# A change to a kernel

A Trainium2 kernel in raw Bass for eight cores. Each change is traced through the code before it is run; then its result is given, and at the end why.

## The inputs

From the reference program:

~~~python
kernel_name = 'mk_conv_preact_d1_conv_nchw384_be76ce'
_drawn_inputs = setup_inputs
def setup_inputs(seed: int = 0):
    np.random.seed(seed)
    _w = jnp.asarray
    def _rec_inputs():
        import jax
        import jax.numpy as jnp
        _gk = jax.random.key(seed)
        x = -4.65e-05 + 0.9999 * jax.random.normal(jax.random.fold_in(_gk, 1), (2, 384, 256, 256), jnp.float32)
        return x
    x = _rec_inputs()
    def _L0_conv_setup():
        import jax, jax.numpy as jnp
        import numpy as np
        B, DIM, H, W = (2, 384, 256, 256)
        HID = DIM * 1
        P = 8
        key = jax.random.key(seed)
        k0, k1, k2, k3, k4 = jax.random.split(key, 5)
        x = jax.random.normal(k0, (B, DIM, H, W), jnp.float32)
        fft_filter = jax.random.normal(k1, (HID, P, P // 2 + 1), jnp.float32)
        w_in = jax.random.normal(k2, (HID, DIM), jnp.float32) * (1.0 / np.sqrt(DIM))
        w_dw = jax.random.normal(k3, (HID, 1, 3, 3), jnp.float32) * (1.0 / 3.0)
        w_out = jax.random.normal(k4, (DIM, HID // 2), jnp.float32) * (1.0 / np.sqrt(HID // 2))
        return {'x': x, 'fft_filter': fft_filter, 'w_in': w_in, 'w_dw': w_dw, 'w_out': w_out}
    _L0_conv_all = _L0_conv_setup()
    _L0_conv_in = {k: v for k, v in _L0_conv_all.items() if k in ('fft_filter', 'w_in', 'w_dw', 'w_out', )}
    del _L0_conv_all
    return {
        "x": x,
        "L0_conv_fft_filter": _L0_conv_in["fft_filter"],
        "L0_conv_w_in": _L0_conv_in["w_in"],
        "L0_conv_w_dw": _L0_conv_in["w_dw"],
        "L0_conv_w_out": _L0_conv_in["w_out"],
    }
def setup_inputs(seed=0):
    import zlib
    import numpy as np
    out = dict(_drawn_inputs(seed))
    spreads = {}
    factors = {}
    for name, (base, spread) in spreads.items():
        noise = np.random.default_rng([zlib.crc32(name.encode()), seed]).standard_normal(out[name].shape)
        drawn = base * np.exp(spread * noise) if base else spread * noise
        out[name] = jnp.asarray(drawn.astype(out[name].dtype))
    for name, factor in factors.items():
        out[name] = (out[name] * factor).astype(out[name].dtype)
    return out
~~~

## The kernel

This version passes the check below. Parts that the changes do not touch are left out, as marked.

~~~python
from contextlib import ExitStack
import concourse.bass as bass
from concourse import mybir
F32 = mybir.dt.float32
F32R = mybir.dt.float32r
ALU = mybir.AluOpType
ACT = mybir.ActivationFunctionType
P = 128
EDGE = 8
NB, CH, H, W = 2, 384, 256, 256
CORES = 8
SIDE = H // 2
KT = CH // P
GROUPS = 32
CPG = CH // GROUPS
EPS = 1e-5
SR = 2 * EDGE
OWN = SIDE // SR
STRIPS = OWN + 1
TW = SIDE + 2
NPAIR = 4
PARTS = SIDE // (NPAIR * EDGE)
GROUPS_X = OWN * PARTS + 2
PC = NPAIR * EDGE
MOST = NPAIR + 1
UNIT = 2
XRING = 6
STRIP_PAIRS = PARTS * NPAIR + 1
PAIRS = OWN * STRIP_PAIRS + 2 * NPAIR + 1
UNITS = -(-PAIRS // UNIT)
# ... lines 31 to 48 stand in the diff
    first = g // PARTS * STRIP_PAIRS + g % PARTS * NPAIR
    return range(first, first + NPAIR + has_more(g)) if g < GROUPS_X else range(0)
def part_of(n):
    S, q = n // STRIP_PAIRS, n % STRIP_PAIRS
    p = min(q // NPAIR, (1 if S == OWN else PARTS - 1))
    return S * PARTS + p, q - p * NPAIR
FIRST_COLS = 3 * PC // 2
WINDOWS = ([(0, 1, SR - 1, 0, FIRST_COLS), (0, 1, SR - 1, FIRST_COLS, SIDE - FIRST_COLS)]
           + [(S, 0, SR, 0, SIDE) for S in range(1, OWN - 1)]
           + [(OWN - 1, 0, SR // 2, 0, SIDE), (OWN - 1, SR // 2, SR // 2, 0, SIDE), (OWN, 0, 1, 0, SIDE)])
# ... lines 59 to 96 left out
def bank_jobs(S, p):
# ... lines 98 to 101 left out
    few = len(pairs_of(g + 1)) < NPAIR
# ... lines 103 to 109 left out
def tensor_share(S, p, i):
    work, until = 0, 0
    for v in range(PARTS):
        pairs = pairs_of(S * PARTS + v + 1)
# ... lines 114 to 123 left out
    use, n = {}, 0
    for S in range(NW + 1):
# ... lines 126 to 142 left out
def dma_before(w):
    return sum(v < w for v in DMA_WINDOWS)
# ... lines 145 to 149 left out
    if tile == 1 and w in TENSOR_WINDOWS:
        return 0
    return (9 if tile == vector_first(w) else 8) - len(dma_taps(tile, w))
def centers_before(tile, w):
# ... lines 154 to 175 stand in the diff
        wi_lo = sb("wi_lo", [P, KT, CH], F32R)
        wo1_hi = sb("wo1_hi", [P, CH], F32R)
        wo1_lo = sb("wo1_lo", [P, CH], F32R)
        wo2_hi = sb("wo2_hi", [P, CH], F32R)
        wo2_lo = sb("wo2_lo", [P, CH], F32R)
        minus_one = sb("minus_one", [P, P], F32R)
        fil = sb("fil", [P, CH])
        dft_s = sb("dft_s", [P, P])
        dftt_s = sb("dftt_s", [P, P])
        taps = sb("taps", [P, KT, 10])
        beta = sb("beta", [P, KT])
# ... lines 187 to 205 stand in the diff
        gs = sem("gs")
        gp = sem("gp")
        ga = sem("ga")
        filter_made = sem("filter_made")
        fil_ready = sem("fil_ready")
        wi_split = sem("wi_split")
        wo_split = sem("wo_split")
        diag_ready = sem("diag_ready")
# ... lines 214 to 216 left out
        xt_in = [sem(f"xt_in{r}") for r in range(XRING)]
        b_done = sem("b_done")
        bx_ready = sem("bx_ready")
        rest_done = sem("rest_done")
        lo_ready = sem("lo_ready")
        a_done = sem("a_done")
# ... lines 223 to 240 left out
        stored = [sem(f"stored{m}") for m in range(KT)]
        late_res_in = [sem(f"late_res_in{m}") for m in range(KT)]
        late_x_in = sem("late_x_in")
        late_stored = sem("late_stored")
# ... lines 245 to 250 stand in the diff
            strip, r0, nr, c0, cols = WINDOWS[w]
            dst = acc[:, k, r0:r0 + nr, c0:c0 + cols]
            centers, by_dmas, others = [], [], []
            for di in (-1, 0, 1):
                for dj in (-1, 0, 1):
                    if k == 1 and w in TENSOR_WINDOWS:
                        continue
                    op = (dst, t_buf[:, strip % 2, k, r0 + 1 + di:r0 + 1 + di + nr, c0 + 1 + dj:c0 + 1 + dj + cols],
                          taps[:, k, (di + 1) * 3 + dj + 1:(di + 1) * 3 + dj + 2])
# ... lines 260 to 264 left out
        def tmp_of(w, k, i):
            return tmp[:, SUM_IN[k] if i == 0 else 1 - SUM_IN[k], area(w)[0]]
        def gelu2(w):
            rows, cols = area(w)
# ... lines 269 to 274 left out
        def y_of(w, m):
            if w == NW - 1:
                return y_last[:, m:m + 1]
            rows, cols = area(w)
            if w == NW - 2:
                return tmp[:, m // 2, SR // 2 * (m % 2):SR // 2 * (m % 2 + 1)]
            return y[:, m, rows, cols]
        def own(x, w, m):
            first, cols = win_strip(w) * SR - 1 + win_first(w), area(w)[1]
            return x[m, :, first:first + win_rows(w), cols]
        def bank(use):
            return ps[:, F_BANKS + M_BANKS + use % O_BANKS]
        def dft_bank(n):
            return ps[:, n % F_BANKS, 0:CH]
        def mix_bank(n):
            return ps[:, F_BANKS + n % M_BANKS, 0:CH]
        def t_bank(S, p, k):
            cols = PC if S < OWN else 2 * PC
            rows = SR if S < OWN else 1
            return bank(USE["t", S, p, k])[:, 0:rows * cols].rearrange("p (r c) -> p r c", c=cols)
# ... lines 295 to 309 stand in the diff
                if u >= XRING:
                    sp.wait_ge(b_done, (u - XRING + 1) * UNIT)
                pairs = min(UNIT, PAIRS - u * UNIT)
                sp.dma_start(xt[:, u % XRING, 0:pairs].rearrange("p q c -> p (q c)"), x_px[u, :, 0:pairs * CH]
                             ).then_inc(xt_in[u % XRING], 16)
            def store(w, m):
                if not 0 <= w < NW:
                    return
                if w >= NW - 2:
                    sp.wait_ge(emptied, USE["y", w, m, len(chunks(w)) - 1] + 1)
                elif w == NW - 3:
                    sp.wait_ge(late_res_in[m], 16)
                else:
                    sp.wait_ge(res_in[m], (w + 1) * 16)
                sp.dma_start(own(out, w, m), y_of(w, m)).then_inc(stored[m] if w < NW - 3 else late_stored, 16)
            def load_late_x():
                sp.wait_ge(gelu_ready, (NW - 3) * 2)
                sp.wait_ge(b_done, PAIRS)
                for w in (NW - 2, NW - 1):
# ... lines 329 to 349 stand in the diff
                    while u < UNITS and pairs and (u - XRING + 1) * UNIT <= pairs[-1] + 1 + AHEAD:
                        load(u)
                        u += 1
                    if p < 2:
# ... lines 354 to 360 left out
            for m in range(KT):
                sp.wait_ge(stored[m], (NW - 3) * 16)
            sp.wait_ge(late_stored, 3 * KT * 16)
        @block.gpsimd
        def _(pool):
            nc.gpsimd.memset(wo2_lo[0:P - LO].bitcast(F32), 0.0).then_inc(wo2_padded, 1)
            pool.wait_ge(stat_ready, KT)
# ... lines 368 to 377 left out
            def fence():
                fences[0] += 1
                pool.wait_ge(pool_step, fences[0])
                nc.gpsimd.tensor_tensor(pool_s[:, 1:2], pool_s[:, 0:1], pool_s[:, 0:1], ALU.add).then_inc(pool_step, 1)
            def add_pair(w, k):
# ... lines 383 to 386 left out
                pool.dma_start(tmp_of(w, k, 0), tmp_of(w, k, 1), accum_op=ALU.add).then_inc(pair_in[k], 16)
            def add_taps(w, k):
# ... lines 389 to 393 left out
                pool.dma_start(acc[:, k, *area(w)], tmp_of(w, k, 0), accum_op=ALU.add).then_inc(tap_in[k], 16)
# ... lines 395 to 403 left out
        def _(pe):
            pe.wait_ge(set_in, 176)
            nc.tensor.matmul(ps[:, 7, 0:CH], sel_s, filt_s, start=True, stop=True).then_inc(filter_made, 1)
# ... lines 407 to 410 left out
            def mean_share(bank):
                pe.wait_ge(gs, 13)
                for k in range(KT):
                    for c in range(KT):
                        mm = nc.tensor.matmul(ps[:, bank, k:k + 1], wi[:, c, k * P:(k + 1) * P], gst[:, 11:12],
                                              start=(c == 0), stop=(c == KT - 1))
                mm.then_inc(gp, 1)
            def forward(n):
                if n >= PAIRS:
                    return
                u, q = divmod(n, UNIT)
                if q == 0:
                    pe.wait_ge(xt_in[u % XRING], (u // XRING + 1) * 16)
                wait(pe, lo_ready, n - F_BANKS + 1)
                for k in range(KT):
                    mm = nc.tensor.matmul(dft_bank(n)[:, k * P:(k + 1) * P],
                                          xt[:, u % XRING, q, k * P:(k + 1) * P], dft_s[:],
                                          start=(k == 0), stop=(k == KT - 1))
                mm.then_inc(b_done, 1)
            def rest(n):
                if n >= PAIRS or n in LOW_BY_VECTOR:
                    return
# ... lines 433 to 446 stand in the diff
                    nc.tensor.matmul(mix_bank(n), hi, wi_lo[:, k], start=False, stop=False)
# ... lines 448 to 456 stand in the diff
                pairs = pairs_of(g)
                if k == 0:
                    pe.wait_ge(tf_ready, pairs[-1] + 1)
                    if g == 0:
                        pe.wait_ge(beta_ready, 1)
                        pe.wait_ge(fil_ready, 1)
                use = USE["t", S, p, k]
                wait(pe, emptied, use - O_BANKS + 1)
                for q in range(NPAIR):
                    o = t_bank(S, p, k)
                    if S == OWN:
                        o = o[:, 0, q * 2 * EDGE:(q + 1) * 2 * EDGE].rearrange("p (a c) -> p a c", a=2)
                        px = by_patch[:, :, 0]
                    else:
                        o = o[:, :, q * EDGE:(q + 1) * EDGE]
                        px = dftt_s[:]
                    mm = nc.tensor.matmul(o, tf[:, pairs[q] % TFRING, k * P:(k + 1) * P], px,
                                          start=True, stop=True)
                mm.then_inc(d_done, 1)
            def inverse_right(S):
                use = USE["right", S]
                pairs = pairs_of(min((S + 1) * PARTS, GROUPS_X) - 1)
                wait(pe, emptied, use - O_BANKS + 1)
# ... lines 480 to 486 left out
            def outward(w, m, n):
# ... lines 488 to 491 left out
                wait(pe, emptied, use - O_BANKS + 1)
# ... lines 493 to 498 left out
                nc.tensor.matmul(o, wo1_lo[:, mw], g1_hi[:, r0:r1, cols], start=False, stop=False)
                nc.tensor.matmul(o, wo1_hi[:, mw], g1_lo[:, r0:r1, cols], start=False, stop=False)
                nc.tensor.matmul(o, wo2_hi[:, mw], g2[:, r0:r1, cols], start=False, stop=False)
                nc.tensor.matmul(o, wo2_lo[:, mw], g2[:, r0:r1, cols],
# ... lines 503 to 505 left out
            def sum_taps(w):
# ... lines 507 to 509 left out
                for n, (r0, r1) in enumerate(chunks(w)):
                    use = USE["taps", w, n]
                    wait(pe, emptied, use - O_BANKS + 1)
                    o = bank(use).rearrange("p (r c) -> p r c", c=SIDE)
                    for tap in range(9):
                        di, dj = tap // 3, tap % 3
                        mm = nc.tensor.matmul(o, tap_diag(tap),
# ... lines 517 to 526 stand in the diff
                through_mixing(n)
            mean_share(6)
            pe.wait_ge(wo_split, 4)
            pe.wait_ge(wo2_padded, 1)
            for S in range(NW + 1):
                for p in range(PARTS):
                    pairs = pairs_of(S * PARTS + p + 1)
                    for i, jobs in enumerate(bank_jobs(S, p)):
                        if i < len(pairs):
                            through_mixing(pairs[i])
# ... lines 537 to 539 left out
                        sum_taps(SUMMED_AFTER[S, p])
        @block.scalar
        def _(act):
            def evacuate_forward(n):
# ... lines 544 to 558 stand in the diff
                    act.wait_ge(tap[k], taps_before(k, w + 1))
                    if k == 2:
                        act.wait_ge(g_ready, w * 2 + 1)
            def evacuate_inverse(S, p, k):
                done = KT * (S * PARTS + p) + S
                rows, cols = (1, 2 * PC) if S == OWN else (SR, PC)
# ... lines 565 to 567 left out
                nc.scalar.activation(t_buf[:, S % 2, k, 2:2 + rows, 1 + p * cols:1 + (p + 1) * cols],
                                     t_bank(S, p, k), ACT.Identity, bias=beta[:, k:k + 1]).then_inc(emptied, 1)
            def evacuate_right(S):
                act.wait_ge(d_done, KT * min((S + 1) * PARTS, GROUPS_X) + S + 1)
                rows = 1 if S == OWN else SR
                for k in range(KT):
                    last = nc.scalar.activation(t_buf[:, S % 2, k, 2:2 + rows, TW - 1],
                                                bank(USE["right", S])[:, k * SR:k * SR + rows],
                                                ACT.Identity, bias=beta[:, k:k + 1])
                last.then_inc(emptied, 1)
            def evacuate_out(w, m, n):
                if w >= NW - 2:
                    return
# ... lines 581 to 586 stand in the diff
                nc.scalar.activation(dst, bank(USE["y", w, m, n])[:, 0:(r1 - r0) * c
                                                                  ].rearrange("p (r c) -> p r c", c=c),
                                     ACT.Identity).then_inc(emptied, 1)
            def evacuate(name, *which):
                {"t": evacuate_inverse, "right": evacuate_right, "y": evacuate_out}[name](*which)
            def halo(S, k):
# ... lines 593 to 596 left out
                nc.scalar.activation(t_buf[:, S % 2, k, 0:2], t_buf[:, (S - 1) % 2, k, SR:SR + 2],
                                     ACT.Identity).then_inc(halo_ready, 1)
            def make_diag():
                act.wait_ge(b_done, PAIRS)
                for n in range(9):
                    nc.scalar.activation(tap_diag(n), minus_one[:].bitcast(F32), ACT.Copy,
                                         scale=taps[:, 1, n:n + 1]).then_inc(diag_made, 1)
            def evacuate_taps(w, n):
# ... lines 605 to 608 left out
                nc.scalar.activation(acc[:, 1, r0:r1], bank(USE["taps", w, n]).rearrange("p (r c) -> p r c", c=SIDE),
                                     ACT.Copy, scale=-1.0).then_inc(emptied, 1)
            def center(w, k, h):
                if not 0 <= w < NW:
                    return
                if h == 0:
# ... lines 615 to 620 stand in the diff
                    ins = nc.scalar.activation(dst[:, rows], src[:, rows], ACT.Copy, scale=weight)
                if h == 1:
                    ins.then_inc(center_ready[k], 1)
            def product(w, k, i, h):
                if not dma_taps(k, w):
                    return
                if h == 0:
                    if (k, i) == (2, 0):
                        act.wait_ge(emptied, t_there(w))
                        wait(act, halo_ready, win_strip(w) * KT)
                        wait(act, pair_in[0], dma_before(w) * 16)
                    elif k == 2:
                        wait(act, tap_in[0], dma_before(w) * 16)
                    else:
                        act.wait_ge((pair_in if i == 0 else tap_in)[2], dma_before(w + 1) * 16)
                _, src, weight = dw_ops(w, k)[1][i]
                rows = half_rows(w, h)
                ins = nc.scalar.activation(tmp_of(w, k, i)[:, rows], src[:, rows], ACT.Copy, scale=weight)
                if h == 1:
                    ins.then_inc(tmp_ready, 1)
            def gelu(w, k, h):
# ... lines 642 to 648 left out
                src = (acc[:, 0] if k == 0 else acc[0:LO, 2])[:, *area(w)]
                dst = src if k == 0 else gelu2(w)
                rows = half_rows(w, h)
                if rows.stop > rows.start:
                    ins = nc.scalar.activation(dst[:, rows], src[:, rows], ACT.Gelu)
                if h == 1:
                    ins.then_inc(gelu_ready, 1)
            def leading_part(w, k, h):
                if not 0 <= w < NW:
                    return
# ... lines 659 to 664 stand in the diff
                if rows.stop > rows.start:
# ... lines 666 to 681 stand in the diff
                def halves(task, *which):
                    return [lambda h=h: task(*which, h) for h in range(2)]
                def whole(task, *which):
                    return [lambda: task(*which)]
# ... lines 686 to 734 left out
                        (c0, [], m[2][:1], m[2][1:], []),
                        (m[3], c1, g2nd[:1], g2nd[1:], []),
                        (h0 + h1, h2, l2, g0[:1], g0[1:]),
                    )
# ... lines 739 to 781 stand in the diff
                done[0] += 1
                ins.then_inc(gs, 1)
                dve.wait_ge(gs, done[0])
            v = [gst[:, n:n + 1] for n in range(12)]
            link(nc.vector.tensor_reduce(v[0], mv[:, :, 0], mybir.AxisListType.X, ALU.add))
            dve.wait_ge(gp, 1)
            link(nc.vector.tensor_scalar(v[9], ps[:, 4, 0:1], -1.0, None, ALU.mult))
            link(nc.vector.tensor_scalar(off[:, 0], mv[:, :, 0], v[9], None, ALU.add))
            link(nc.vector.tensor_tensor(off[:, 1], off[:, 0], off[:, 0], ALU.mult))
            link(nc.vector.tensor_tensor(off[:, 2], off[:, 1], mv[:, :, 1], ALU.add))
            link(nc.vector.tensor_reduce(v[3], off[:, 2], mybir.AxisListType.X, ALU.add))
            dve.wait_ge(gp, 2)
            link(nc.vector.tensor_scalar(v[4], ps[:, 5, 0:1], EPS, None, ALU.add))
            dve.wait_ge(ga, 1)
            link(nc.vector.reciprocal(v[6], v[5]))
            link(nc.vector.tensor_tensor(v[7], v[6], v[6], ALU.mult))
            link(nc.vector.tensor_tensor(v[8], v[7], v[4], ALU.mult))
            link(nc.vector.tensor_scalar(v[7], v[8], -0.5, 1.5, ALU.mult, ALU.add))
            link(nc.vector.tensor_tensor(v[10], v[6], v[7], ALU.mult))
            for k in range(KT):
                nc.vector.tensor_scalar(wi_hi[:, k], wi[:, k], v[10], None, ALU.mult).then_inc(wi_split, 1)
                dve.wait_ge(wi_split, 2 * k + 1)
                nc.vector.scalar_tensor_tensor(wi_lo[:, k], wi[:, k], v[10], wi_hi[:, k].bitcast(F32),
                                               ALU.mult, ALU.subtract).then_inc(wi_split, 1)
            link(nc.vector.tensor_tensor(v[11], v[9], v[10], ALU.mult))
            dve.wait_ge(zeroed, 2)
            dve.wait_ge(fil_ready, 1)
            def filtered(n):
                dve.wait_ge(a_done, n + 1)
# ... lines 811 to 813 left out
                nc.vector.tensor_tensor(tf[:, n % TFRING], mix_bank(n), fil[:], ALU.mult).then_inc(tf_ready, 1)
                low_part(n + AHEAD)
            def low_part(n):
                if n not in LOW_BY_VECTOR:
                    return
                dve.wait_ge(bx_ready, n + 1)
                if n == LOW_BY_VECTOR.start:
                    dve.wait_ge(lo_ready, n)
                wait(dve, a_done, n - BXRING + 1)
                nc.vector.tensor_tensor(bx_lo[:, n % BXRING], dft_bank(n), bx_hi[:, n % BXRING].bitcast(F32),
                                        ALU.subtract).then_inc(lo_ready, 1)
            def window(w):
                def first(k, op):
                    dst, src, weight = op
# ... lines 828 to 833 stand in the diff
                    if n == 0 and k != vector_first(w):
                        dve.wait_ge(center_ready[k], centers_before(k, w + 1))
                    wait(dve, tap[k], taps_before(k, w) + n)
                    nc.vector.scalar_tensor_tensor(dst, src, weight, dst, ALU.mult, ALU.add).then_inc(tap[k], 1)
                def product(k):
                    second = 2 if w in TENSOR_WINDOWS else 0
                    dve.wait_ge(gelu_ready, w * 2 + (2 if k == second else 1))
                    if k == 0:
                        if w in TENSOR_WINDOWS:
                            dve.wait_ge(emptied, USE["taps", w, len(chunks(w)) - 1] + 1)
# ... lines 844 to 846 left out
                        nc.vector.tensor_tensor(a, a, acc[:, 0, *area(w)], ALU.mult).then_inc(g_ready, 1)
                    else:
                        a = acc[P - LO:P, 2, *area(w)]
                        nc.vector.tensor_tensor(a, a, gelu2(w), ALU.mult).then_inc(g_ready, 1)
# ... lines 851 to 869 left out
            def rest_of_g(w, k):
                dve.wait_ge(g1_ready if k == 1 else g2_ready, w * 2 + 1)
                wait(dve, w_done, products_before(there_before(w)))
                if k == 1:
                    nc.vector.tensor_tensor(g1_lo[:, *area(w)], acc[:, 1, *area(w)],
                                            g1_hi[:, *area(w)].bitcast(F32), ALU.subtract).then_inc(g1_ready, 1)
                else:
                    nc.vector.tensor_tensor(g2[0:LO, *area(w)], acc[P - LO:P, 2, *area(w)],
                                            g2[P - LO:P, *area(w)].bitcast(F32), ALU.subtract).then_inc(g2_ready, 1)
            def plus_x(w, i):
# ... lines 880 to 887 left out
                nc.vector.tensor_tensor(y_rows, bank(use)[:, 0:(r1 - r0) * SIDE].rearrange("p (r c) -> p r c", c=SIDE),
                                        y_rows, ALU.add).then_inc(emptied, 1)
# ... lines 890 to 892 left out
            nc.vector.tensor_tensor(beta[:], ps[:, 6, 0:KT], taps[:, :, 9], ALU.mult).then_inc(beta_ready, 1)
            for S in range(NW + 1):
# ... lines 895 to 907 left out
                elif w == NW - 1:
                    ops = last_taps[6:7] + rests[:1] + last_taps[7:9] + rests[1:]
                    left = last_taps[9:] + last_products
# ... lines 911 to 927 left out
                at = 0
                for p in range(PARTS):
                    pairs = pairs_of(S * PARTS + p + 1)
                    for i in range(len(pairs) + 1):
# ... lines 932 to 938 left out
                        at = until
                        if i < len(pairs):
                            filtered(pairs[i])
def _constants(np):
    rows = np.arange(EDGE)
# ... lines 944 to 963 left out
    dft = np.zeros((2, EDGE, EDGE, 2, n))
    for patch in range(2):
        dft[patch, :, :, patch, :] = basis.transpose(1, 2, 0)
    dft = dft.reshape(P, P).astype(np.float32)
    entries = np.stack(entries).reshape(n, -1)
    select = np.concatenate([entries, entries]).T.astype(np.float32)
    group = np.arange(P) // (CPG // KT)
    group_mean = ((group[:, None] == group[None, :]) / CPG).astype(np.float32)
    return {"dft": dft, "dft_t": dft.T, "select": select, "group_mean": group_mean,
            "diag": -np.eye(P, dtype=np.float32)}
def kernel(x, L0_conv_fft_filter, L0_conv_w_in, L0_conv_w_dw, L0_conv_w_out):
    import numpy as np
    import concourse.bacc as bacc
    from concourse.bass_utils import run_bass_kernel_spmd as run
    order = np.concatenate([np.arange(P), HID2 + np.arange(P), np.arange(P, HID2), HID2 + np.arange(P, HID2)])
    inner = np.arange(CH).reshape(P, KT).T.reshape(-1)
    x = np.asarray(x)
    w_in, w_dw, w_out = np.asarray(L0_conv_w_in), np.asarray(L0_conv_w_dw), np.asarray(L0_conv_w_out)
    fft = np.asarray(L0_conv_fft_filter)
    shared = {"w_in": w_in[order].T[inner], "w_out": w_out.T, **_constants(np)}
    shared = {k: np.ascontiguousarray(v) for k, v in shared.items()}
# ... lines 985 to 996 stand in the diff
            px = np.zeros((UNITS, P, UNIT, CH), np.float32)
            for g in range(GROUPS_X):
                S, p = g // PARTS, g % PARTS
                for q in range(NPAIR + has_more(g)):
                    if S < OWN:
                        pair = patches[2 * S:2 * S + 2, p * NPAIR + q]
                    else:
                        pair = patches[n - 1, 2 * (p * NPAIR + q):2 * (p * NPAIR + q) + 2]
# ... lines 1005 to 1018 stand in the diff
    out = nc.dram_tensor("out", (KT, P, SIDE, SIDE), F32, kind="ExternalOutput").ap()
    conv_kernel(nc, *args, out)
    r = run(nc, [{f"in_{n}": m[n] for n in names} for m in maps], core_ids=list(range(CORES)))
    images = []
    for b in range(NB):
        quarters = []
        for c in range(CORES // NB):
            turn = slice(None, None, -1 if c // 2 else 1), slice(None, None, -1 if c % 2 else 1)
            quarters.append(r.results[b * (CORES // NB) + c]["out"].reshape(CH, SIDE, SIDE)[(slice(None), *turn)])
        images.append(np.concatenate([np.concatenate(quarters[:2], axis=2), np.concatenate(quarters[2:], axis=2)],
                                     axis=1))
    return np.stack(images)
~~~

## The check

Each version is built for the chip and then run in the instruction-level simulator with its race detector on. The run must end, and the outputs must be finite and agree with the reference within bounds. A version can fail by a data race, a semaphore race, a deadlock, NaN or inf, wrong values, a read of memory that it has not written, or a refusal by the build. The simulator fills memory that was never written with NaN and refuses most reads of bytes that still belong to an earlier tile.

## Change 1, to the kernel above

~~~diff
--- before.py
+++ after.py
@@ -31,18 +31,33 @@
 AHEAD = 3
 BXRING = AHEAD + 2
 TFRING = 2 * NPAIR + 1
-LOW_BY_VECTOR = range(AHEAD, 2 * STRIP_PAIRS + NPAIR)
+STASH = 24
+KEPT = STASH - 2
+PRE = STASH + AHEAD
+LOW_BY_VECTOR = range(PRE, 2 * STRIP_PAIRS + NPAIR)
 def rests_before(n):
     return n - len(range(LOW_BY_VECTOR.start, min(max(n, LOW_BY_VECTOR.start), LOW_BY_VECTOR.stop)))
 F_BANKS, M_BANKS, O_BANKS = 3, 2, 3
 EARLY = 16
 BN = 512
 CHUNK = 2048
-NCHUNK = H * W // CHUNK
+LEFT = H * W - STASH * P
+HEAD = LEFT % CHUNK
+SIZES = [HEAD] + LEFT // CHUNK * [CHUNK]
+NCHUNK = len(SIZES)
 IN_PIECES = KT * NCHUNK - 2
 RING = 6
+SMALL_FROM, UNITS_FROM, SPLITS_AT = 2, 6, 12
+ENTRIES = 1 + LEFT // BN
+MERGED = 22
 HID2 = CH // 2
 LO = HID2 - P
+def stash_unit_chunk(u):
+    return UNITS_FROM + 3 * u // 2
+def stash_pairs_at(n):
+    return [p for p in range(STASH) if stash_unit_chunk(p // UNIT) + 7 + p % UNIT == n]
+def entries_before(c):
+    return 1 + sum(SIZES[:c]) // BN
 def has_more(g):
     return g % PARTS == PARTS - 1 or g == GROUPS_X - 1
 def pairs_of(g):
@@ -154,22 +169,24 @@
     return sum(tile != vector_first(v) and not (tile == 1 and v in TENSOR_WINDOWS) for v in range(w))
 def taps_before(tile, w):
     return sum(vector_taps(tile, v) for v in range(w))
-def conv_kernel(nc, x_all, x_px, x_own, w_in, w_out, w_dw, filt, dft, dft_t, select, group_mean, diag, out):
+def conv_kernel(nc, x_head, x_all, x_px, x_own, w_in, w_out, w_dw, filt, dft, dft_t, select, group_mean, diag, out):
     with ExitStack() as ctx:
         def sb(name, shape, dt=F32):
             return ctx.enter_context(nc.sbuf_tensor(name, shape, dt))
         def sem(name):
             return ctx.enter_context(nc.semaphore(name))
         t_buf = sb("t_buf", [P, 2, KT, SR + 2, TW])
+        with nc.sbuf_tensor("kept", [P, KEPT, 2, CH], F32R) as kept:
+            pass
         acc = sb("acc", [P, KT, SR, SIDE])
+        g1_hi = sb("g1_hi", [P, SR, SIDE], F32R)
+        g1_lo = sb("g1_lo", [P, SR, SIDE], F32R)
+        g2 = sb("g2", [P, SR, SIDE], F32R)
         y = sb("y", [P, KT, SR, SIDE])
         xt = sb("xt", [P, XRING, UNIT, CH])
         bx_hi = sb("bx_hi", [P, BXRING, CH], F32R)
         bx_lo = sb("bx_lo", [P, BXRING, CH], F32R)
         tmp = sb("tmp", [P, TMPS, SR, SIDE])
-        g1_hi = sb("g1_hi", [P, SR, SIDE], F32R)
-        g1_lo = sb("g1_lo", [P, SR, SIDE], F32R)
-        g2 = sb("g2", [P, SR, SIDE], F32R)
         pool_s = sb("pool_s", [P, 2])
         tf = sb("tf", [P, TFRING, CH])
         wi_hi = sb("wi_hi", [P, KT, CH], F32R)
@@ -187,19 +204,27 @@
         mv = sb("mv", [P, KT, 2])
         off = sb("off", [P, 3, KT])
         gst = sb("gst", [P, 12])
-        gmean_s = tmp[:, 0].rearrange("p a b -> p (a b)")[:, 0:P]
+        tmp0 = tmp[:, 0].rearrange("p a b -> p (a b)")
+        gmean_s = tmp0[:, 0:P]
+        sel_s = tmp0[0:40, P:2 * P]
+        filt_s = tmp0[0:40, 2 * P:2 * P + CH]
+        diag_s = tmp0[:, 2 * P + CH:3 * P + CH]
+        wo_raw = tmp0[:, 3 * P + CH:3 * P + 3 * CH].rearrange("p (k c) -> p k c", k=2)
         wi = tmp[:, 1].rearrange("p a b -> p (a b)")[:, 0:KT * CH].rearrange("p (k c) -> p k c", k=KT)
         ring = t_buf[:].rearrange("p a k r c -> p (a k r c)")[:, 0:RING * CHUNK].rearrange("p (n c) -> p n c", n=RING)
-        y0 = y[:, 0].rearrange("p a b -> p (a b)")
-        y1 = y[:, 1].rearrange("p a b -> p (a b)")
-        bnst = y0[:, 0:NCHUNK * (CHUNK // BN) * 6]
-        sel_s = y1[0:40, 0:P]
-        filt_s = y1[0:40, P:P + CH]
-        diag_s = y1[:, P + CH:2 * P + CH]
-        wo_raw = y1[:, 2 * (P + CH):2 * (P + CH) + 2 * CH].rearrange("p (k c) -> p k c", k=2)
+        y2 = y[:, 2].rearrange("p a b -> p (a b)")
+        bnst = y2[:, 512:512 + ENTRIES * 6]
+        ac_st = y2[:, 1280:1280 + KT * STASH * 6].rearrange("p (k c) -> p k c", k=KT)
+        dcs = y2[:, 1728:1728 + KT * STASH * 2].rearrange("p (k n a) -> p k n a", k=KT, a=2)
+        few = [y2[:, 1888 + n:1889 + n] for n in range(16)]
+        few_mv, few_st = y2[:, 1888:1892], y2[:, 1892:1898]
+        acc_free, g_free, y_free = 8, 16, KEPT
         ps = ctx.enter_context(nc.psum_tensor("ps", [P, 8, 512], F32))
         set_in = sem("set_in")
         chunk_in = [sem(f"chunk_in{r}") for r in range(RING)]
+        few_made = sem("few_made")
+        ac_done = sem("ac_done")
+        merged = sem("merged")
         piece_in = [[sem(f"piece_in{n}_{i}") for i in range(CHUNK // BN)] for n in range(KT * NCHUNK - IN_PIECES)]
         chunk_used = sem("chunk_used")
         stat_ready = sem("stat_ready")
@@ -245,6 +270,10 @@
         def wait(eng, s, value):
             if value > 0:
                 eng.wait_ge(s, value)
+        def hi_of(n):
+            return kept[:, n, 0] if n < KEPT else bx_hi[:, n % BXRING]
+        def lo_of(n):
+            return kept[:, n, 1] if n < KEPT else bx_lo[:, n % BXRING]
         def t_whole(S):
             return USE["right", S] + 1
         def dw_ops(w, k):
@@ -295,15 +324,14 @@
         block = ctx.enter_context(nc.Block())
         @block.sync
         def _(sp):
-            for dst, src in ((wi[:], w_in.rearrange("(k p) o -> p k o", p=P)),
-                             (gmean_s, group_mean),
-                             (wo_raw[:, 0], w_out[0:P]),
-                             (wo_raw[0:LO, 1], w_out[P:HID2]),
-                             (wo_raw[P - LO:P, 1], w_out[P:HID2]),
-                             (diag_s, diag),
-                             (dft_s[:], dft), (dftt_s[:], dft_t), (sel_s, select), (filt_s, filt),
-                             (taps[:], w_dw.rearrange("(k p) o -> p k o", p=P))):
-                sp.dma_start(dst, src).then_inc(set_in, 16)
+            small = ((dft_s[:], dft), (diag_s, diag), (sel_s, select), (filt_s, filt),
+                     (wo_raw[:, 0], w_out[0:P]),
+                     (wo_raw[0:LO, 1], w_out[P:HID2]),
+                     (wo_raw[P - LO:P, 1], w_out[P:HID2]),
+                     (dftt_s[:], dft_t),
+                     (taps[:], w_dw.rearrange("(k p) o -> p k o", p=P)),
+                     (gmean_s, group_mean),
+                     (wi[:], w_in.rearrange("(k p) o -> p k o", p=P)))
             def load(u):
                 if u >= UNITS:
                     return
@@ -329,21 +357,29 @@
                     for m in range(KT):
                         sp.dma_start(y_of(w, m), own(x_own, w, m)).then_inc(late_x_in, 16)
             for n in range(KT * NCHUNK):
+                at = 2 * (n - SMALL_FROM)
+                for dst, src in small[max(at, 0):max(at + 2, 0)]:
+                    sp.dma_start(dst, src).then_inc(set_in, 16)
+                for u in range(STASH // UNIT):
+                    if n == stash_unit_chunk(u):
+                        load(u)
                 if n == KT * NCHUNK - EARLY:
-                    for u in range(2):
+                    for u in range(STASH // UNIT, STASH // UNIT + 2):
                         load(u)
                 wait(sp, chunk_used, n - RING + 1)
                 if n < IN_PIECES:
-                    sp.dma_start(ring[:, n % RING],
-                                 x_all[n // NCHUNK, n % NCHUNK]).then_inc(chunk_in[n % RING], 16)
+                    k, c = n // NCHUNK, n % NCHUNK
+                    sp.dma_start(ring[:, n % RING, 0:SIZES[c]], x_all[k, c - 1] if c else x_head[k]
+                                 ).then_inc(chunk_in[n % RING], 16)
                     continue
                 for i in range(CHUNK // BN):
                     piece = slice(i * BN, (i + 1) * BN)
-                    sp.dma_start(ring[:, n % RING, piece], x_all[n // NCHUNK, n % NCHUNK, :, piece]
+                    sp.dma_start(ring[:, n % RING, piece], x_all[n // NCHUNK, n % NCHUNK - 1, :, piece]
                                  ).then_inc(piece_in[n - IN_PIECES][i], 16)
-            for u in range(2, XRING):
+            u = STASH // UNIT + 2
+            while (u - XRING + 1) * UNIT <= PRE:
                 load(u)
-            u = XRING
+                u += 1
             for S in range(NW + 1):
                 for p in range(PARTS):
                     pairs = pairs_of(S * PARTS + p + 1)
@@ -433,14 +469,16 @@
                 if n == 0:
                     pe.wait_ge(diag_ready, 1)
                 pe.wait_ge(bx_ready, n + 1)
-                nc.tensor.matmul(dft_bank(n), minus_one[:], bx_hi[:, n % BXRING], start=False, stop=True,
+                if n < STASH:
+                    pe.wait_ge(ac_done, n + 1)
+                nc.tensor.matmul(dft_bank(n), minus_one[:], hi_of(n), start=False, stop=True,
                                  skip_group_check=True).then_inc(rest_done, 1)
             def mix(n):
                 pe.wait_ge(lo_ready, n + 1)
                 wait(pe, tf_ready, n - M_BANKS + 1)
                 for k in range(KT):
-                    hi = bx_hi[:, n % BXRING, k * P:(k + 1) * P]
-                    lo = bx_lo[:, n % BXRING, k * P:(k + 1) * P]
+                    hi = hi_of(n)[:, k * P:(k + 1) * P]
+                    lo = lo_of(n)[:, k * P:(k + 1) * P]
                     if n == 0:
                         pe.wait_ge(wi_split, 2 * (k + 1))
                     nc.tensor.matmul(mix_bank(n), hi, wi_hi[:, k], start=(k == 0), stop=False)
@@ -448,9 +486,11 @@
                     mm = nc.tensor.matmul(mix_bank(n), lo, wi_hi[:, k], start=False, stop=(k == KT - 1))
                 mm.then_inc(a_done, 1)
             def through_mixing(n):
-                forward(n + AHEAD)
+                if n + AHEAD >= PRE:
+                    forward(n + AHEAD)
                 mix(n)
-                rest(n + AHEAD - 1)
+                if n + AHEAD - 1 >= PRE:
+                    rest(n + AHEAD - 1)
             by_patch = dftt_s[:].rearrange("f (a r c) -> f a r c", a=2, c=EDGE)
             def inverse(S, p, k):
                 g = S * PARTS + p
@@ -517,10 +557,9 @@
                                               t_buf[:, win_strip(w) % 2, 1, r0 + di:r1 + di, dj:dj + SIDE],
                                               start=(tap == 0), stop=(tap == 8))
                     mm.then_inc(summed, 1)
-            for n in range(AHEAD):
+            for n in range(PRE):
                 forward(n)
-                if n < AHEAD - 1:
-                    rest(n)
+                rest(n)
             for n in range(2):
                 group_sum(n, 4 + n)
             for n in pairs_of(0):
@@ -544,15 +583,19 @@
                 if n >= PAIRS:
                     return
                 act.wait_ge(b_done, n + 1)
-                wait(act, a_done, n - BXRING + 1)
-                nc.scalar.activation(bx_hi[:, n % BXRING], dft_bank(n), ACT.Identity).then_inc(bx_ready, 1)
+                if n < STASH:
+                    first = dft_bank(n).rearrange("p (k a f) -> p k a f", k=KT, a=2)[:, :, :, 0]
+                    nc.scalar.activation(dcs[:, :, n], first, ACT.Identity)
+                if n - BXRING >= KEPT:
+                    act.wait_ge(a_done, n - BXRING + 1)
+                nc.scalar.activation(hi_of(n), dft_bank(n), ACT.Identity).then_inc(bx_ready, 1)
             def evacuate_rest(n):
                 if n >= PAIRS or n in LOW_BY_VECTOR:
                     return
                 act.wait_ge(rest_done, rests_before(n) + 1)
                 if n == LOW_BY_VECTOR.stop:
                     act.wait_ge(lo_ready, n)
-                nc.scalar.activation(bx_lo[:, n % BXRING], dft_bank(n), ACT.Identity).then_inc(lo_ready, 1)
+                nc.scalar.activation(lo_of(n), dft_bank(n), ACT.Identity).then_inc(lo_ready, 1)
             def buffer_free(S, k):
                 if S >= 2:
                     w = S - 1
@@ -581,6 +624,8 @@
                 act.wait_ge(w_done, products_before(w) + m * len(chunks(w)) + n + 1)
                 if n == 0:
                     wait(act, stored[m], there_before(w) * 16)
+                    if w == 0:
+                        act.wait_ge(a_done, y_free)
                 r0, r1 = chunks(w)[n]
                 dst = y_of(w, m)[:, r0 - win_first(w):r1 - win_first(w)]
                 c = dst.shape[2]
@@ -615,6 +660,8 @@
                     act.wait_ge(emptied, t_there(w))
                     wait(act, halo_ready, win_strip(w) * KT)
                     wait(act, (g_ready, g1_ready, g2_ready)[k], there_before(w) * 2)
+                    if w == 0:
+                        act.wait_ge(a_done, acc_free)
                 dst, src, weight = dw_ops(w, k)[0][0]
                 rows = half_rows(w, h)
                 if rows.stop > rows.start:
@@ -659,6 +706,8 @@
                 if h == 0:
                     act.wait_ge(g_ready, w * 2 + (2 if k == 1 else 1))
                     wait(act, w_done, products_before(there_before(w)))
+                    if w == 0:
+                        act.wait_ge(a_done, g_free)
                 half = slice(0, P) if k == 1 else slice(P - LO, P)
                 rows = slice(win_first(w) + half_rows(w, h).start, win_first(w) + half_rows(w, h).stop)
                 at = half, rows, area(w)[1]
@@ -666,16 +715,12 @@
                     ins = nc.scalar.activation((g1_hi if k == 1 else g2)[at], acc[:, k][at], ACT.Identity)
                 if h == 1:
                     ins.then_inc(g1_ready if k == 1 else g2_ready, 1)
-            for n in range(AHEAD):
+            for n in range(PRE):
                 evacuate_forward(n)
-                if n < AHEAD - 1:
-                    evacuate_rest(n)
+                evacuate_rest(n)
             act.wait_ge(gs, 7)
             nc.scalar.activation(gst[:, 5:6], gst[:, 4:5], ACT.Sqrt).then_inc(ga, 1)
             act.wait_ge(zeroed, 2)
-            for n in pairs_of(0):
-                evacuate_forward(n + AHEAD)
-                evacuate_rest(n + AHEAD - 1)
             act.wait_ge(beta_ready, 1)
             for S in range(NW + 1):
                 w = S
@@ -739,43 +784,92 @@
                 for p in range(PARTS):
                     pairs = pairs_of(S * PARTS + p + 1)
                     for i in range(MOST):
-                        if i < len(pairs):
+                        if i < len(pairs) and pairs[i] + AHEAD >= PRE:
                             evacuate_forward(pairs[i] + AHEAD)
                         for task in between[p][i]:
                             task()
-                        if i < len(pairs):
+                        if i < len(pairs) and pairs[i] + AHEAD - 1 >= PRE:
                             evacuate_rest(pairs[i] + AHEAD - 1)
                         for job in bank_jobs(S, p)[i]:
                             evacuate(*job)
         @block.vector
         def _(dve):
-            dve.wait_ge(set_in, 176)
-            nc.vector.tensor_copy(minus_one[:], diag_s).then_inc(diag_ready, 1)
-            for k, hi in enumerate((wo1_hi, wo2_hi)):
-                nc.vector.tensor_copy(hi[:], wo_raw[:, k]).then_inc(wo_split, 1)
-            dve.wait_ge(wo_split, 2)
-            for k, (hi, lo) in enumerate(((wo1_hi, wo1_lo), (wo2_hi, wo2_lo))):
-                rows = slice(P - LO if k else 0, P)
-                nc.vector.tensor_tensor(lo[rows], wo_raw[rows, k], hi[rows].bitcast(F32),
-                                        ALU.subtract).then_inc(wo_split, 1)
-            dve.wait_ge(filter_made, 1)
-            nc.vector.tensor_copy(fil[:], ps[:, 7, 0:CH]).then_inc(fil_ready, 1)
+            def split_weights():
+                dve.wait_ge(set_in, 176)
+                nc.vector.tensor_copy(minus_one[:], diag_s).then_inc(diag_ready, 1)
+                for k, hi in enumerate((wo1_hi, wo2_hi)):
+                    nc.vector.tensor_copy(hi[:], wo_raw[:, k]).then_inc(wo_split, 1)
+                dve.wait_ge(wo_split, 2)
+                for k, (hi, lo) in enumerate(((wo1_hi, wo1_lo), (wo2_hi, wo2_lo))):
+                    rows = slice(P - LO if k else 0, P)
+                    nc.vector.tensor_tensor(lo[rows], wo_raw[rows, k], hi[rows].bitcast(F32),
+                                            ALU.subtract).then_inc(wo_split, 1)
+                dve.wait_ge(filter_made, 1)
+                nc.vector.tensor_copy(fil[:], ps[:, 7, 0:CH]).then_inc(fil_ready, 1)
+            def kept_statistics(n):
+                dve.wait_ge(b_done, n + 1)
+                both = dft_bank(n).rearrange("p (k a f) -> p k a f", k=KT, a=2)
+                for k in range(KT):
+                    ins = nc.vector.bn_stats(ac_st[:, k, n * 6:(n + 1) * 6], both[:, k, :, 1:])
+                ins.then_inc(ac_done, 1)
+            made = [0]
+            def few_link(ins):
+                made[0] += 1
+                ins.then_inc(few_made, 1)
+                dve.wait_ge(few_made, made[0])
+            def kept_entry(k):
+                dve.wait_ge(ac_done, STASH)
+                dve.wait_ge(bx_ready, STASH)
+                few_link(nc.vector.bn_aggr(few_mv[:, 0:2], ac_st[:, k]))
+                few_link(nc.vector.bn_stats(few_st, dcs[:, k].rearrange("p n a -> p (n a)")))
+                few_link(nc.vector.bn_aggr(few_mv[:, 2:4], few_st))
+                few_link(nc.vector.tensor_tensor(few[10], few[0], few[0], ALU.mult))
+                few_link(nc.vector.tensor_tensor(few[11], few[10], few[1], ALU.add))
+                few_link(nc.vector.tensor_scalar(few[12], few[3], float(STASH), None, ALU.mult))
+                few_link(nc.vector.tensor_scalar(few[13], few[11], STASH * (P - 2) / 2, None, ALU.mult))
+                for half in range(2):
+                    at = 3 * half
+                    few_link(nc.vector.memset(bnst[:, at:at + 1], STASH * P / 2))
+                    few_link(nc.vector.tensor_scalar(bnst[:, at + 1:at + 2], few[2], 1 / EDGE, None, ALU.mult))
+                    few_link(nc.vector.tensor_tensor(bnst[:, at + 2:at + 3], few[12], few[13], ALU.add))
+            last = entries_before(MERGED) - 1
+            aggregated = bnst[:, last * 6:]
             for n in range(KT * NCHUNK):
                 k, c = n // NCHUNK, n % NCHUNK
+                if n == SPLITS_AT:
+                    split_weights()
                 if c == 0 and k:
                     dve.wait_ge(stat_ready, k)
+                    kept_entry(k)
                 if n < IN_PIECES:
                     dve.wait_ge(chunk_in[n % RING], (n // RING + 1) * 16)
-                for i in range(CHUNK // BN):
+                for i in range(SIZES[c] // BN):
                     if n >= IN_PIECES:
                         dve.wait_ge(piece_in[n - IN_PIECES][i], 16)
-                    at = (c * (CHUNK // BN) + i) * 6
+                    at = (entries_before(c) + i) * 6
                     ins = nc.vector.bn_stats(bnst[:, at:at + 6],
                                              ring[:, n % RING, i * BN:(i + 1) * BN])
                 ins.then_inc(chunk_used, 1)
+                for pair in stash_pairs_at(n):
+                    kept_statistics(pair)
+                if k == KT - 1 and c == MERGED - 1:
+                    dve.wait_ge(chunk_used, n + 1)
+                    nc.vector.bn_aggr(mv[:, k], bnst[:, 0:(last + 1) * 6]).then_inc(merged, 1)
+                    dve.wait_ge(merged, 1)
+                    seen = STASH * P + sum(SIZES[:MERGED])
+                    for half in range(2):
+                        at = 3 * half
+                        nc.vector.memset(aggregated[:, at:at + 1], seen / 2).then_inc(merged, 1)
+                        nc.vector.tensor_copy(aggregated[:, at + 1:at + 2], mv[:, k, 0:1]).then_inc(merged, 1)
+                        nc.vector.tensor_scalar(aggregated[:, at + 2:at + 3], mv[:, k, 1:2], seen / 2, None,
+                                                ALU.mult).then_inc(merged, 1)
                 if c == NCHUNK - 1:
+                    if k == 0:
+                        kept_entry(0)
                     dve.wait_ge(chunk_used, n + 1)
-                    nc.vector.bn_aggr(mv[:, k], bnst).then_inc(stat_ready, 1)
+                    if k == KT - 1:
+                        dve.wait_ge(merged, 7)
+                    nc.vector.bn_aggr(mv[:, k], aggregated if k == KT - 1 else bnst).then_inc(stat_ready, 1)
             dve.wait_ge(stat_ready, KT)
             done = [0]
             def link(ins):
@@ -828,6 +922,8 @@
                     dve.wait_ge(emptied, t_there(w))
                     wait(dve, halo_ready, win_strip(w) * KT)
                     wait(dve, g_ready if k == 0 else g2_ready, there_before(w) * 2)
+                    if w == 0:
+                        dve.wait_ge(a_done, acc_free)
                     nc.vector.tensor_scalar(dst, src, weight, None, ALU.mult).then_inc(tap[k], 1)
                 def other(k, n, op):
                     dst, src, weight = op
@@ -985,12 +1081,16 @@
     reverse = (-np.arange(EDGE)) % EDGE
     maps = []
     for b in range(NB):
-        image = np.ascontiguousarray(x[b][inner].reshape(KT, P, NCHUNK, CHUNK).transpose(0, 2, 1, 3))
         for c in range(CORES // NB):
             turn = slice(None, None, -1 if c // 2 else 1), slice(None, None, -1 if c % 2 else 1)
             mine = x[b][(slice(None), *turn)]
             taps = w_dw[order][:, 0][(slice(None), *turn)]
             filt = fft[order][:, reverse] if c // 2 != c % 2 else fft[order]
+            outside = np.ones((H, W), bool)
+            for q in range(STASH):
+                S, at = divmod(q, STRIP_PAIRS)
+                outside[S * SR:(S + 1) * SR, at * EDGE:(at + 1) * EDGE] = False
+            left = mine[inner][:, outside].reshape(KT, P, LEFT)
             n = SIDE // EDGE + 1
             patches = mine[inner, :n * EDGE, :n * EDGE].reshape(CH, n, EDGE, n, EDGE).transpose(1, 3, 2, 4, 0)
             patches = patches.reshape(n, n, EDGE * EDGE, CH)
@@ -1005,14 +1105,15 @@
                     u, at = divmod(pairs_of(g)[q], UNIT)
                     px[u, :pair.shape[0] * EDGE * EDGE, at] = pair.reshape(-1, CH)
             maps.append({
-                "x_all": image,
+                "x_head": np.ascontiguousarray(left[:, :, :HEAD]),
+                "x_all": np.ascontiguousarray(left[:, :, HEAD:].reshape(KT, P, LEFT // CHUNK, CHUNK).transpose(0, 2, 1, 3)),
                 "x_px": px.reshape(UNITS, P, UNIT * CH),
                 "x_own": np.ascontiguousarray(mine[:, :SIDE, :SIDE].reshape(KT, P, SIDE, SIDE)),
                 "w_dw": np.ascontiguousarray(np.concatenate([taps.reshape(CH, 9), filt[:, 0, 0:1]], axis=1)),
                 "filt": np.ascontiguousarray(filt.reshape(CH, -1).T),
                 **shared,
             })
-    names = ("x_all", "x_px", "x_own", "w_in", "w_out", "w_dw", "filt", "dft", "dft_t", "select", "group_mean", "diag")
+    names = ("x_head", "x_all", "x_px", "x_own", "w_in", "w_out", "w_dw", "filt", "dft", "dft_t", "select", "group_mean", "diag")
     nc = bacc.Bacc("TRN2", target_bir_lowering=False, num_devices=CORES)
     args = [nc.dram_tensor(f"in_{n}", maps[0][n].shape, mybir.dt.from_np(maps[0][n].dtype),
                            kind="ExternalInput").ap() for n in names]
~~~

### Trace

1. The diff in order.
   - Constants: STASH 24, KEPT 22, PRE 27, LOW_BY_VECTOR, SIZES/HEAD/NCHUNK, ENTRIES, MERGED.
   - Buffers: `kept` is allocated and released before `acc`; g1_hi, g1_lo and g2 move ahead of `y`; setup inputs move into tmp[:, 0]; statistics move into y[:, 2]. New semaphores are few_made, ac_done and merged.
   - SP: small loads and stash units are spread among the chunk loads, and x_head is added.
   - PE: 27 pairs of forward/rest run ahead of time, and mix reads hi_of/lo_of.
   - ACT: dcs copy, slot wait from 27 on, a_done waits at w == 0.
   - DVE: split_weights at chunk 12, kept_statistics, kept_entry, the merge at chunk 22 of tile 2, a_done wait in `first`.
   - Host: stash pixels are removed from x_all.

2. Layout. One kept entry is 2\*384\*4 = 3072 bytes, so 22 take 67584. Above t_buf, `acc` takes 24576 = 8 entries, the three g buffers 24576 more (to entry 16), and y starts at 49152. y[:, 2] starts at 65536, so kept ends 2048 bytes into it, word 512. bnst is 512..1250 (123 entries), ac_st 1280..1712, dcs 1728..1872, few 1888..1904, inside 2048 words. few_mv, few_st (1892..1898) and few[10..13] do not overlap. The constants 8, 16 and KEPT match these edges. This relies on `acc` receiving the released base, which the printed allocation order suggests.

3. tmp[:, 0]: gmean 0..128, sel 128..256, filt 256..640, diag 640..768, wo_raw 768..1536. No overlap. All eleven loads are issued: n=2 gives small[0:2], n=7 gives small[10:12], one item; n=0 and 1 give empty slices. 11\*16 = 176.

4. Chunks. LEFT = 65536-3072 = 62464, HEAD = 1024, NCHUNK = 31, 93 chunks, IN_PIECES = 91. x_all has 30 full chunks indexed c-1. Pieces serve n = 91, 92, whose sizes are 2048. Entry indices: c=0 at 1, c=1 at 3, the last chunk ends at 123.

5. Could the startup deadlock? Stash unit u is loaded at 6+3u//2: 6, 7, 9, 10, ..., 22. Pair p is measured 7 or 8 chunks later: pair 0 at 13, 1 and 2 at 14, pair 23 at 30.
   - load(6) at n=15 waits b_done 2, which needs rest(0), so ac_done 1, given by DVE at chunk 13, already issued; diag_ready comes at chunk 12.
   - load(8) at n=18 waits b_done 6, so ac_done 5, pair 4 at chunk 16.
   - load(11) at n=22 waits b_done 12, so ac_done 11, pair 10 at chunk 20.
   - Units 12 and 13 go at n=77, and 14..18 after the chunks; load(18) waits b_done 26, which unit 12 supplies. Unit 19 waits until pair 24, where forward(27) comes from unit 13.
   
   No cycle.

6. PSUM banks in the run-ahead. forward(n) waits lo_ready n-2. rest(n) waits bx_ready n+1 and ac_done n+1, so its accumulation into the bank follows both readers. rest(24..26) needs no statistics. rests_before(n) is n up to 27 and 27 at n=38. The count agrees.

7. Does anything order the two readers? ACT reads dft_bank(n) after b_done n+1, and `dve.wait_ge(b_done, n + 1)` precedes bn_stats on the same bank. Nothing orders them. The Trainium skill, PSUM page, says ACT and DVE reads of one bank and quadrant at once collide on the chip. The bytes are only read, so a byte-level race does not exist; whether the check objects rests on its treatment of read against read. DVE usually arrives many chunks after the pair is loaded, so real overlap is unlikely. This stays an open risk.

8. Ring slots. Entries 22..26 take bx slots 2, 3, 4, 0, 1 for the first time. n=27 takes slot 2 and waits a_done 23, both in evacuate_forward and in low_part. low_part(27) is called by filtered(24) and first waits lo_ready 27, all from ACT. PE's forward(27) and ACT's evacuate_forward(27) sit at pair 24 too. The handover works. Removing ACT's pairs_of(0) loop loses nothing, as those pairs are below PRE.

9. Numerics of kept_entry. DC/8 is the patch mean provided entry 0 of the basis is the orthonormal DC, in left-out lines. AC values: 24\*126 = 3024; few[13] = 1512\*(mean²+var), few[12] = 24\*var(DC), which is half of 48 values. Counts are 1536 per half. The sum of squared deviations splits correctly. dcs is written by ACT before the bx_ready activation on a FIFO queue, and DVE waits bx_ready 24. The few chain waits after each link.

10. Merge. entries_before(22) = 87, last = 86. The aggregate of 87 entries waits chunk_used; merged 1 orders the rewrite of entry 86; seen = 47104, half 23552. The final aggregate of entries 86..122 waits merged 7 = 1+6. Entries 87 on are later chunks. kept_entry(1) and (2) rewrite entry 0 after stat_ready. Correct.

11. Operand form: `both[:, k, :, 1:]` is [P, 2, 63], strided, into bn_stats with six outputs. The Trainium skill does not say that bn_stats refuses a second free dimension; 126 elements is even and under 512. dcs [P, 3, 2] matches `first`.

12. Reuse of kept. acc's first writers at w=0, ACT center and DVE first, wait a_done 8. g1_hi and g2 by leading_part wait 16; rest_of_g follows through g1_ready/g2_ready. y by evacuate_out waits 22. Could these block? mix up to 26 needs only prepared pairs, tf_ready, PE's position and, at pair 0, wi_split; S=1, p=0, i=0 mixes pair 21, giving a_done 22, and window 0's output is expected no earlier. The body of gelu2 is left out; if it lay in a g buffer, the gelu would need its own cover, and the printed lines do not show it.

13. Host mask: q divmod 17 gives strips 0 and 1, 16 rows by 8 columns, matching patches[2S:2S+2, column], including column 16. Channel order uses `inner` in both. 24\*128 pixels are removed exactly once.

14. Weighing: no certain fault follows. The riskiest new accesses are the parallel bank reads of step 7 (followed safely by `pe.wait_ge(ac_done, n + 1)`) and the overlay, closed by the a_done waits at 8, 16 and 22. The forecast is a pass, with a race or bank conflict as the likeliest alternative.

Verdict before the run: it passes the check (chance of passing: 66 in 100).

### Result

The version failed with a data race.

~~~text
PsumBankConflict: PSUM bank conflict (core 0): DVE READ(ps) and the earlier Activation READ(ps) both use PSUM bank 0, partitions 0-31, and nothing orders them: the earlier instruction is Activation instruction #2 and engine DVE is only synchronized with Activation instructions through #0.
Prior Instruction I-4458 : ACT Activation out=[dt.float32r@kept_set:[[16896, 128], [1, 384]]] in=[dt.float32@ps_set:[[4096, 128], [1, 384]], 0, 1, 0] func=ActivationFunctionType.Identity  update:S[bx_ready]++1
Current Instruction I-6137 : DVE BNStats wait:S[b_done]>=1 out=[dt.float32@y_set+5376:[[6144, 128], [1, 6]]] in=[dt.float32@ps_set+1:[[4096, 128], [64, 2], [1, 63]]] 
~~~

## Trying a fix

Step 7 found this. DVE's BNStats, waiting only for `b_done` >= 1, reads bank 0 unordered with Activation #2, the copy into `kept` that raises `bx_ready`. A `bx_ready` wait in `kept_statistics` covers both Activation reads of every stash pair; later readers already follow `ac_done`.

~~~diff
--- before.py
+++ after.py
@@ -808,5 +808,5 @@
                 nc.vector.tensor_copy(fil[:], ps[:, 7, 0:CH]).then_inc(fil_ready, 1)
             def kept_statistics(n):
-                dve.wait_ge(b_done, n + 1)
+                dve.wait_ge(bx_ready, n + 1)
                 both = dft_bank(n).rearrange("p (k a f) -> p k a f", k=KT, a=2)
                 for k in range(KT):
~~~

`bx_ready` n+1 follows `b_done` n+1 and both reads by ACT, so DVE reads alone, and `rest(n)` still waits for `ac_done`. No cycle arises: ACT reaches pair n after `evacuate_rest(n - 1)`, which needs only earlier statistics. A later fault hidden by this early stop remains possible, above all in the reuse of `kept`, where `gelu2` is not printed; a pass is more likely. Chance of passing: 77 in 100.

The patched version passed the check.

The run confirms that ordering DVE's statistics after ACT's two reads removes the conflict, and that no later fault in the reuse of `kept` stops this check; the patched version was not run on a chip. The patch cures the fault and gives up only the overlap of these reads in one bank, which the fault consisted of. It makes `dve.wait_ge(bx_ready, STASH)` in `kept_entry` redundant. No other printed place needs mending.

## Why change 1 failed

The PSUM page of the Trainium skill states the deciding rule: ACT and DVE reads in one bank and quadrant raise `PSUM_COLLISION` when they overlap, and mostly return wrong data. Before the change, DVE read a `dft_bank` only in `low_part`, behind `dve.wait_ge(bx_ready, n + 1)`. `kept_statistics` came without that wait. A chip would be harmed whenever the reads coincide.

The trace in hindsight. Step 7 found the exact pair and cited the rule, then excused it with "The bytes are only read, so a byte-level race does not exist" and "real overlap is unlikely". The check counts a PSUM bank conflict among data races, and its detector asks for an order, not for likely timing.

The timing excuse, "DVE usually arrives many chunks after the pair is loaded", is no support. A loaded pair is not yet transformed, and PE issues `forward(n + 1)` only after `rest(n)`, which waits for DVE's statistics of pair n. Pairs 1 and 2 are both measured after chunk 14, so at pair 2 DVE goes straight to waiting for the same `b_done` increment as ACT.

Step 14 is wrong in "no certain fault follows" and in its forecast. The line it cites, `pe.wait_ge(ac_done, n + 1)`, does hold back PE's later write, but orders nothing between the two readers. The patched version supplies that order and passes.

Step 8 says low_part(27) "first waits lo_ready 27, all from ACT". In the printed order it first waits `bx_ready, n + 1`. Its conclusion is unaffected.

To carry over. When a change adds a second engine's read of a PSUM bank in a quadrant that another engine reads, check that semaphores order the two reads, directly or through a chain over another engine. A shared wait on the producer, or a later writer that waits for both, does not order them.
